# A change to a kernel

A Trainium2 kernel in Tile for eight cores. Each change is traced through the code before it is run; then its result is given, and at the end why.

## The inputs

From the reference program:

~~~python
kernel_name = 'mk_prb_d1_jaxref_r4_0bb327'
_drawn_inputs = setup_float32
def setup_float32(seed: int=0):
    np.random.seed(seed)
    _w = jnp.asarray
    def _L0_attn_setup():
        import jax, jax.numpy as jnp
        import numpy as np
        H = 16
        SEG = 512
        DIL = 8
        BLOCK_M = 64
        key = jax.random.key(0)
        k1, k2, k3 = jax.random.split(key, 3)
        B, M, D = (2, 2048, 256)
        x = jax.random.normal(k1, (B, M, D), dtype=jnp.float32)
        Wqkv = jax.random.normal(k2, (3 * D, D), dtype=jnp.float32) * 0.02
        Wout = jax.random.normal(k3, (D, D), dtype=jnp.float32) * 0.02
        return {'x': x, 'Wqkv': Wqkv, 'Wout': Wout}
    _L0_attn_in = _L0_attn_setup()
    def _L0_ffn_setup():
        import jax, jax.numpy as jnp
        import numpy as np
        HIDDEN = 256
        INTER = 1024
        key = jax.random.key(0)
        k1, k2, k3, k4, k5 = jax.random.split(key, 5)
        hidden_states = jax.random.normal(k1, (4, 512, HIDDEN), dtype=jnp.float32)
        W1 = jax.random.normal(k2, (HIDDEN, INTER), dtype=jnp.float32) * (1.0 / np.sqrt(HIDDEN))
        b1 = jax.random.normal(k3, (INTER,), dtype=jnp.float32) * 0.02
        W2 = jax.random.normal(k4, (INTER, HIDDEN), dtype=jnp.float32) * (1.0 / np.sqrt(INTER))
        b2 = jax.random.normal(k5, (HIDDEN,), dtype=jnp.float32) * 0.02
        return {'hidden_states': hidden_states, 'W1': W1, 'b1': b1, 'W2': W2, 'b2': b2}
    _L0_ffn_in = _L0_ffn_setup()
    _d = {'L0_attn_x': _L0_attn_in['x'], 'L0_attn_Wqkv': _L0_attn_in['Wqkv'], 'L0_attn_Wout': _L0_attn_in['Wout'], 'L0_ffn_W1': _L0_ffn_in['W1'], 'L0_ffn_b1': _L0_ffn_in['b1'], 'L0_ffn_W2': _L0_ffn_in['W2'], 'L0_ffn_b2': _L0_ffn_in['b2']}
    _x0 = _d['L0_attn_x']
    _d['L0_attn_x'] = jax.random.normal(jax.random.fold_in(jax.random.key(0), 1), (16, 1024, 256), dtype=_x0.dtype)
    del _x0
    return _d
def setup_float32(seed=0):
    import zlib
    import numpy as np
    out = dict(_drawn_inputs(seed))
    spreads = {}
    factors = {'L0_attn_Wqkv': 5.357, 'L0_attn_Wout': 5.332, 'L0_ffn_b1': 4.93, 'L0_ffn_b2': 3.541}
    for name, (base, spread) in spreads.items():
        noise = np.random.default_rng([zlib.crc32(name.encode()), seed]).standard_normal(out[name].shape)
        drawn = base * np.exp(spread * noise) if base else spread * noise
        out[name] = jnp.asarray(drawn.astype(out[name].dtype))
    for name, factor in factors.items():
        out[name] = (out[name] * factor).astype(out[name].dtype)
    return out
def setup_inputs():
    return {k: jnp.asarray(v).astype(jnp.bfloat16) for k, v in setup_float32(0).items()}
~~~

## The kernel

This version passes the check below.

~~~python
import numpy as np
import ml_dtypes
import concourse.bass as bass
import concourse.tile as tile
from concourse import mybir
from concourse.libnrt import ArmIdentity, get_dma_mask_from_physical
BF = mybir.dt.bfloat16
F32 = mybir.dt.float32
ACT = mybir.ActivationFunctionType
ALU = mybir.AluOpType
AX = mybir.AxisListType
NSEG = 4
NJ = 4
D = 256
INTER = 1024
PA = {ArmIdentity(k, n=128).logical: ArmIdentity(k, n=128).pa for k in range(128)}
ORDER = """
vbd:G warm:A bn_0_0:D bn_0_2:D rs_0_0:A wqt_0:P0 wqt_1:P1 xn_0_1:D rs_0_2:A xn_0_0:D wqe_1:A
xt_0_0:P2 xn_0_3:D xn_0_2:D wqe_0:A wqt_2:P3 bn_1_0:D xt_0_1:P1 xte_0_0:A b1t:P0 xte_0_1:A b1e:D
bn_1_2:D f1a_0_0:P2 wqe_2:A kk_0:P0 f1_0_6:P1 kke_0:A rs_1_0:G qq_0_1:P3 bn_2_0:D f1e_0_6:A
f1_0_0:P f1_0_2:P0 qqe_0_1:A f1_0_4:P1 f1e_0_0:A xn_1_3:G sc_0_1_0:P0 xn_1_1:D sc_0_1_1:P1
f1e_0_4:A f1_0_5:P3 xn_1_2:D xn_1_0:D f1e_0_2:A mx_0_1_0:D f1a_0_1:P2 rs_2_0:G xt_1:P1 f1e_0_5:A
qq_0_0:P0 xte_1:A mx_0_1_1:D rd_2_2:G f1_0_3:P3 f1_0_1:P xn_2_3:G qqe_0_0:A f1_1_1:P1 sb_0_1_0:D
f1e_0_1:A f1_1_5:P0 f1e_0_3:A xn_2_2:G f1_1_0:P2 sb_0_1_1:D f1e_1_1:A kk_1:P3 sc_0_0_1:P0
kke_1:A xn_2_1:G f1e_1_5:A f1_1_6:P1 bn_3_0:D f1e_1_0:A f1_1_2:P3 f1_1_4:P0 f1e_1_6:A xn_2_0:G
f1e_1_2:A sc_0_0_0:P1 f1e_1_4:D vv_0:P2 ex_0_1_0:A kb_1:G mx_0_0_1:D xt_2:P1 rd_2_1:G qq_1_0:P3
vve_0:A rs_3_0:G xte_2:A f1_1_7:P0 mx_0_0_0:D qq_1_1:P2 qqe_1_0:A f1_2_3:P1 sb_0_0_1:D xn_3_1:G
qqe_1_1:A qq_2_1:P3 f1e_2_3:A qq_2_0:P2 sb_0_0_0:D f1e_1_7:A xk_2:G sc_1_1_1:P0 qqe_2_0:A
kk_2:P1 xn_3_2:G vv_2:P0 qqe_2_1:A mx_1_1_1:D sc_1_1_0:P1 kke_2:A vve_2:A wot:P2 xn_3_3:G
ex_0_1_1:A f1_2_0:P3 mx_1_1_0:D f1_0_7:P1 woe:A f2_0_0_0:P0 rd_1_0:G sb_1_1_1:D f1e_0_7:A
f2_0_1_0:P kb_2:G ex_0_0_1:A f1_2_6:P2 xn_3_0:G sb_1_1_0:D f1_1_3:P1 f1e_2_0:A f2_0_1_1:P
f1e_2_6:A rd_1_1:G f1e_1_3:D sc_2_1_1:P0 sc_2_1_0:P1 ex_0_0_0:A xt_3:P3 rd_2_0:G mx_2_1_1:D
rd_3_3:G ad_0_1:P2 xte_3:A f1_2_5:P1 mx_2_1_0:D xk_1:G f2_0_0_1:P ln_0_1:A rd_3_2:G ad_0_0:P3
f1e_2_5:A sb_2_1_1:D f1_2_4:P2 rd_0_0:G ln_0_0:A an_0_0:P1 rd_2_3:G f1e_2_4:A sb_2_1_0:D
qq_3_1:P3 rd_1_3:G re_0_0:A f1_3_4:P2 rd_3_0:G qqe_3_1:A nm_0_0:D sc_1_0_1:P0 f1e_3_4:A xk_3:G
sc_1_0_0:P1 an_0_1:P3 mx_1_0_0:D re_0_1:A kk_3:P1 rd_0_3:G f2_0_2_0:P2 kke_3:A ex_1_1_1:A
f2_0_3_0:P rd_0_1:G mx_1_0_1:D f2_0_2_1:P kb_3:G ex_2_1_1:A f1_3_0:P1 rd_1_2:G nm_0_1:D
f2_0_3_1:P f1e_3_0:A rd_3_1:G sb_1_0_1:D op_0_1:P f1_2_2:P3 ex_1_1_0:A rd_0_2:G f1_3_1:P1
sb_1_0_0:D f1e_2_2:A op_0_0:P op_0_3:P op_0_2:P f1e_3_1:A fi_0_0:D vv_1:P3 ex_1_0_0:A
sc_2_0_0:P0 fi_0_1:D sc_2_0_1:P1 f2_1_0_0:P1 mx_2_0_0:D vve_1:A f2_1_0_1:P ex_1_0_1:A f1_2_1:P0
mx_2_0_1:D ad_1_1:P2 f1e_2_1:A ad_1_0:P3 f2_1_1_0:P ln_1_0:A sb_2_0_0:D qq_3_0:P0 re_1_0:A
f2_1_1_1:P ln_1_1:A sb_2_0_1:D an_1_0:P3 qqe_3_0:A f1_3_7:P2 re_1_1:A nm_1_0:D an_1_1:P0
f1e_3_7:A sc_3_1_1:P0 nm_1_1:D sc_3_1_0:P1 ex_2_0_0:A f2_1_2_0:P3 mx_3_1_0:D op_1_0:P f2_1_2_1:P
ex_2_1_0:A op_1_1:P mx_3_1_1:D f1_2_7:P2 ex_2_0_1:A f2_1_3_0:P fi_1_0:D f2_1_3_1:P f1e_2_7:A
sb_3_1_0:D ad_2_1:P0 ad_2_0:P1 an_2_1:P2 ln_2_0:A op_1_2:P sb_3_1_1:D op_1_3:P ln_2_1:A
f2_2_2_0:P1 re_2_1:A an_2_0:P0 fi_1_1:D sc_3_0_1:P1 re_2_0:A sc_3_0_0:P0 nm_2_1:D vv_3:P3
f2_2_2_1:P mx_3_0_0:D vve_3:A ex_3_1_0:A f1_3_2:P2 f2_2_0_0:P3 nm_2_0:D f1e_3_2:A f2_2_3_0:P
mx_3_0_1:D ex_3_1_1:A f2_2_3_1:P op_2_2:P f1_3_6:P0 sb_3_0_0:D op_2_3:P f1e_3_6:A ad_3_1:P2
fi_2_1:D f2_2_1_0:P ex_3_0_0:A op_2_1:P sb_3_0_1:D op_2_0:P f2_2_0_1:P ln_3_1:A f1_3_3:P0
ex_3_0_1:A f2_2_1_1:P f1e_3_3:D an_3_1:P1 re_3_1:A fi_2_0:D ad_3_0:P2 f1_3_5:P0 ln_3_0:A
nm_3_1:D an_3_0:P3 f1e_3_5:D re_3_0:A f2_3_2_0:P0 nm_3_0:D f2_3_2_1:P op_3_2:P f2_3_1_0:P2
fi_3_2:D f2_3_1_1:P op_3_1:P f2_3_3_0:P1 fi_3_1:D op_3_3:P f2_3_3_1:P f2_3_0_0:P1 fi_3_3:D
f2_3_0_1:P op_3_0:P fi_3_0:D
"""
PE_SUB = []
WARM = 7
F1_HALVES = [(0, 0), (0, 1)]
SPLIT = 2
STORES = """
own_0_0 own_0_1 own_0_2 own_0_3 recv_0 recv_1 recv_2 recv_3 own_1_0 own_1_1 recv_4 own_1_2
own_1_3 recv_5 recv_6 recv_7 own_2_2 own_2_3 recv_8 recv_9 own_2_0 own_2_1 recv_10 recv_11
own_3_2 own_3_1 recv_12 own_3_3 recv_13 own_3_0 recv_14 recv_15 recv_16
"""
PO_POOLS = "spsp"
def input_shard_spec():
    return {"L0_attn_x": (("core_a", "core_b", "hbm"), None, None)}
def kernel(tc, ins, outs):
    nc = tc.nc
    x, Wqkv, Wout = ins["L0_attn_x"], ins["L0_attn_Wqkv"], ins["L0_attn_Wout"]
    W1, b1, W2, b2 = ins["L0_ffn_W1"], ins["L0_ffn_b1"], ins["L0_ffn_W2"], ins["L0_ffn_b2"]
    out = outs[0]
    xv = x.rearrange("b t d -> (b t) d").rearrange("(s j p) d -> s p j d", s=NSEG, j=NJ, p=128)
    ov = out.rearrange("b t d -> (b t) d").rearrange(
        "(r s j p) d -> s j p r d", r=8, s=NSEG, j=NJ, p=128)
    ident_d = nc.inline_tensor(np.eye(128, dtype=ml_dtypes.bfloat16), name="ident_c")
    p = np.arange(128)
    mask_np = np.stack([((p // 16) % 2 == 0), ((p // 16) % 2 == 1)], axis=1).astype(np.float32)
    mask_d = nc.inline_tensor(mask_np, name="mask_c")
    with (
        tc.sbuf_pool(name="const", bufs=1) as cp,
        tc.sbuf_pool(name="persist", bufs=1) as pp,
        tc.sbuf_pool(name="work", bufs=2) as wp,
        tc.psum_pool(name="ps_sc", bufs=1) as ps_sc,
        tc.psum_pool(name="ps_p", bufs=1) as ps_p,
    ):
        xs = [pp.tile([128, NJ, D], BF, name=f"x{s}") for s in range(NSEG)]
        ident = cp.tile([128, 128], BF, name="ident")
        mask = cp.tile([128, 2], F32, name="mask")
        wqkv_raw = cp.tile([128, 6, D], BF, name="wqkv_raw")
        wout_raw = cp.tile([128, 2, D], BF, name="wout_raw")
        w1 = cp.tile([128, 2, INTER], BF, name="w1")
        w2 = cp.tile([128, 8, D], BF, name="w2")
        b1r = cp.tile([8, 128], BF, name="b1r")
        b2b = cp.tile([128, D], BF, name="b2b")
        wqkv_v = Wqkv.rearrange("(c p) d -> p c d", p=128)
        nc.sync.dma_start(out=xs[0][:, 0:2], in_=xv[0][:, 0:2])
        nc.scalar.dma_start(out=xs[0][:, 2:4], in_=xv[0][:, 2:4])
        nc.sync.dma_start(out=wqkv_raw[:, 0:2], in_=wqkv_v[:, 0:2])
        nc.scalar.dma_start(out=ident[:], in_=ident_d[:, :])
        for e in (2, 4):
            nc.sync.dma_start(out=wqkv_raw[:, e:e + 2], in_=wqkv_v[:, e:e + 2])
        nc.sync.dma_start(out=xs[1][:], in_=xv[1])
        nc.sync.dma_start(out=b1r[:], in_=b1.rearrange("(c p) -> c p", p=128))
        nc.sync.dma_start(out=mask[:], in_=mask_d[:, :])
        w1_v = W1.rearrange("(c p) i -> p c i", p=128)
        for i in (0, 512):
            nc.sync.dma_start(out=w1[:, :, i:i + 512], in_=w1_v[:, :, i:i + 512])
        nc.sync.dma_start(out=xs[2][:], in_=xv[2])
        nc.sync.dma_start(out=xs[3][:], in_=xv[3])
        nc.sync.dma_start(out=wout_raw[:], in_=Wout.rearrange("(c p) d -> p c d", p=128))
        nc.sync.dma_start(out=w2[:], in_=W2.rearrange("(c p) d -> p c d", p=128))
        nc.sync.dma_start(out=b2b[:], in_=b2[:].partition_broadcast(128))
        vbd = pp.tile([128, NSEG, 8, 32], BF, name="vbd")
        wqkvT = cp.tile([128, 2, 3 * D], BF, name="wqkvT")
        woutT = cp.tile([128, 2, D], BF, name="woutT")
        b1T = cp.tile([128, 8], F32, name="b1T")
        rx = pp.tile([128, NSEG, 7, NJ, D], BF, name="rx")
        def per_seg(pool, shape, dt, name):
            return [pool.tile(shape, dt, name=f"{name}{s}") for s in range(NSEG)]
        sts = per_seg(pp, [128, NJ, 6], F32, "st")
        mvs = per_seg(pp, [128, NJ, 2], F32, "mv")
        lnvs = per_seg(pp, [128, NJ], F32, "lnv")
        rstds = per_seg(pp, [128, NJ], F32, "rstd")
        xns = per_seg(pp, [128, NJ, D], BF, "xn")
        xnTs = per_seg(pp, [128, 2, 512], BF, "xnT")
        qTs = per_seg(pp, [128, 2, 512], BF, "qT")
        kbds = per_seg(pp, [128, 2, 2, 64], BF, "kbd")
        xbs = per_seg(pp, [128, NJ, D], F32, "xb")
        hTs = per_seg(pp, [128, 8, 512], BF, "hT")
        atTs = qTs
        ofs = xns
        live = {}
        czs = [pp.tile([128, 4, 32], BF, name=f"cz{k}") for k in range(2)] if PE_SUB else []
        wz = xns[NSEG - 1][:].rearrange("p a b -> p (a b)")[:, 0:512]
        mhalf = cp.tile([128, NJ], F32, name="mhalf")
        eps_ln = cp.tile([128, 1], F32, name="eps_ln")
        eps_den = cp.tile([128, 1], F32, name="eps_den")
        onesbd = cp.tile([128, 32], BF, name="onesbd")
        ws = per_seg(pp, [128, 8, 512], BF, "w")
        sds = [pp.tile([128, 1024], BF, name=f"sd{k}") for k in range(4 if PE_SUB else 5)]
        sds.append(wqkv_raw[:].rearrange("p a b -> p (a b)")[:, 0:1024])
        free_sd = list(range(len(sds)))
        def wtile(s):
            return ws[s]
        E = mybir.EngineType
        by_letter = {"P": nc.tensor, "A": nc.scalar, "D": nc.vector, "G": nc.gpsimd}
        banks = [ps_p.tile([128, 512], F32, name=f"p{k}") for k in range(4)]
        scs = [ps_sc.tile([128, 2, 512], F32, name=f"sc{k}") for k in range(2)]
        slot = [0]
        def bank(shape, dt):
            t = banks[slot[0]][:] if dt is F32 else banks[slot[0]][:].bitcast(dt)
            t = t[:, 0:int(np.prod(shape[1:]))]
            return t if len(shape) == 2 else t.rearrange("p (a b) -> p a b", a=shape[1])
        def copy(eng, dst, src):
            (nc.scalar.copy if eng is nc.scalar else nc.vector.tensor_copy)(dst, src)
        def xk(s, dc):
            return xnTs[s][:, dc].rearrange("p (k e) -> p k e", e=8)[:, :, 0]
        def u_warm(eng):
            nc.scalar.preload_act_table_set("natural_log_exp_and_others")
        def u_vbd(eng):
            nc.gpsimd.memset(vbd[:], 0.0)
            nc.gpsimd.memset(onesbd[:], 0.0)
            nc.gpsimd.memset(onesbd[0:64, 0:16], 1.0)
            nc.gpsimd.memset(onesbd[64:128, 16:32], 1.0)
            if PE_SUB:
                for cz in czs:
                    nc.gpsimd.memset(cz[:], 0.0)
        def u_wqt(eng, part):
            e0, e1 = ((0, 2), (2, 4), (4, 6))[part]
            pt = live["wq", part] = bank([128, 2, (e1 - e0) * 128], BF)
            for dc in range(2):
                for ec in range(e0, e1):
                    nc.tensor.transpose(pt[:, dc, (ec - e0) * 128:(ec - e0 + 1) * 128],
                                        wqkv_raw[:, ec, dc * 128:(dc + 1) * 128], ident[:])
        def u_wqe(eng, part):
            e0, e1 = ((0, 2), (2, 4), (4, 6))[part]
            copy(eng, wqkvT[:, :, e0 * 128:e1 * 128], live["wq", part][:])
        def u_b1t(eng):
            live["b1"] = bank([128, 8], BF)
            nc.tensor.transpose(live["b1"][:], b1r[:], ident[0:8, 0:8])
        def u_b1e(eng):
            copy(eng, b1T[:], live["b1"][:])
        def u_wot(eng):
            pt = live["wo"] = bank([128, 2, D], BF)
            for dc in range(2):
                for ec in range(2):
                    nc.tensor.transpose(pt[:, dc, ec * 128:(ec + 1) * 128],
                                        wout_raw[:, ec, dc * 128:(dc + 1) * 128], ident[:])
        def u_woe(eng):
            copy(eng, woutT[:], live["wo"][:])
        def u_bn(eng, s, a):
            b = a + 2 if s < 2 else NJ
            for j in range(a, b):
                nc.vector.bn_stats(sts[s][:, j, :], xs[s][:, j, :])
            for j in range(a, b):
                nc.vector.bn_aggr(mvs[s][:, j, :], sts[s][:, j, :])
        def u_rs(eng, s, a):
            b = a + 2 if s == 0 else NJ
            if eng is nc.scalar:
                nc.scalar.activation(lnvs[s][:, a:b], mvs[s][:, a:b, 1], ACT.Ln, bias=eps_ln[:])
                nc.scalar.activation(rstds[s][:, a:b], lnvs[s][:, a:b], ACT.Exp, scale=-0.5)
            else:
                nc.gpsimd.tensor_scalar(lnvs[s][:, a:b], mvs[s][:, a:b, 1], 1e-5, None, ALU.add)
                nc.gpsimd.tensor_tensor(rstds[s][:, a:b], lnvs[s][:, a:b], mhalf[:, a:b], ALU.pow)
        def u_xn(eng, s, j):
            eng.tensor_scalar(xns[s][:, j, :], xs[s][:, j, :], mvs[s][:, j, 0:1],
                              rstds[s][:, j:j + 1], ALU.subtract, ALU.mult)
        def u_rd(eng, s, j):
            nc.gpsimd.tensor_tensor(xbs[s][:, j, :], xs[s][:, j, :], b2b[:], ALU.add)
        def u_xt(eng, s, h=None):
            j0, j1 = (0, NJ) if h is None else (2 * h, 2 * h + 2)
            pt = live["xt", s, h] = bank([128, 2, (j1 - j0) * 128], BF)
            for j in range(j0, j1):
                for dc in range(2):
                    nc.tensor.transpose(pt[:, dc, (j - j0) * 128:(j - j0 + 1) * 128],
                                        xns[s][:, j, dc * 128:(dc + 1) * 128], ident[:])
        def u_xte(eng, s, h=None):
            dst = xnTs[s][:] if h is None else xnTs[s][:, :, h * 256:(h + 1) * 256]
            copy(eng, dst, live["xt", s, h][:])
        def u_kk(eng, s):
            pk = live["kk", s] = bank([128, 2, 64], F32)
            for c in range(2):
                for dc in range(2):
                    nc.tensor.matmul(pk[:, c, :], wqkvT[:, dc, D + c * 128:D + (c + 1) * 128],
                                     xk(s, dc), start=(dc == 0), stop=(dc == 1))
        def u_kke(eng, s):
            pk = live["kk", s]
            if s > 0:
                kr = live["kr", s] = wp.tile([128, 2, 64], BF, name="kr")
                copy(eng, kr[:], pk[:])
                return
            for h2 in range(2):
                if eng is nc.scalar:
                    eng.activation(kbds[s][:, :, h2, :], pk[:], ACT.Copy, scale=mask[:, h2:h2 + 1])
                else:
                    eng.tensor_scalar(kbds[s][:, :, h2, :], pk[:], mask[:, h2:h2 + 1], None, ALU.mult)
        def u_kb(eng, s):
            nc.gpsimd.tensor_tensor(kbds[s][:], live["kr", s][:].unsqueeze(2).broadcast_to([128, 2, 2, 64]),
                                    mask[:].unsqueeze(1).unsqueeze(3).broadcast_to([128, 2, 2, 64]), ALU.mult)
        def u_qq(eng, s, c):
            pq = live["qq", s, c] = bank([128, 512], F32)
            for dc in range(2):
                nc.tensor.matmul(pq[:], wqkvT[:, dc, c * 128:(c + 1) * 128], xnTs[s][:, dc, :],
                                 start=(dc == 0), stop=(dc == 1))
        def u_qqe(eng, s, c):
            copy(eng, qTs[s][:, c, :], live["qq", s, c][:])
        def u_xk(eng, s):
            live["xk", s] = wp.tile([128, 2, 128], BF, name="xk")
            for h2 in range(2):
                eng.tensor_copy(live["xk", s][:, :, 64 * h2:64 * h2 + 64],
                                xnTs[s][:].rearrange("p c (k e) -> p c k e", e=8)[:, :, :, 0])
        def u_vv(eng, s):
            pv = live["vv", s] = bank([128, 8, 32], F32)
            for dc in range(2):
                if s > 0:
                    nc.tensor.matmul(pv[:].rearrange("p a b -> p (a b)"), live["xk", s][:, dc, :],
                                     wqkvT[:, dc, 2 * D:3 * D], start=(dc == 0), stop=(dc == 1))
                    continue
                for h2 in range(2):
                    nc.tensor.matmul(pv[64 * h2:64 * h2 + 64].rearrange("p a b -> p (a b)"), xk(s, dc),
                                     wqkvT[:, dc, 2 * D:3 * D], start=(dc == 0), stop=(dc == 1))
        def u_vve(eng, s):
            pv = live["vv", s]
            copy(eng, vbd[0:64, s, :, 0:16], pv[0:64, :, 0:16])
            copy(eng, vbd[64:128, s, :, 16:32], pv[64:128, :, 16:32])
        def blocks(sc):
            return sc[:].rearrange("p h (n m) -> p (h n) m", m=64)
        def u_sc(eng, s, c, h):
            sc = live["sc", s, c, h] = scs[slot[0]]
            for k in range(2):
                rows = slice(64 * h + 32 * k, 64 * h + 32 * k + 32)
                nc.tensor.matmul(sc[:, k, :], kbds[s][rows, c].rearrange("p a b -> p (a b)"),
                                 qTs[s][rows, c, :], start=True, stop=(s, c, h) not in PE_SUB)
        def u_mx(eng, s, c, h):
            if (s, c, h) in PE_SUB:
                cm = live["mx", s, c, h] = czs[PE_SUB.index((s, c, h)) % 2]
                dst = cm[:, 2 * h:2 * h + 2, 0:8]
                src = live["sc", s, c, h][:].rearrange("p h (n m) -> p h n m", m=64)
            else:
                cm = live["mx", s, c, h] = wp.tile([128, 16], F32, name="cm", bufs=4)
                dst, src = cm[:], blocks(live["sc", s, c, h])
            nc.vector.tensor_reduce(dst, src, AX.X, ALU.max)
        def u_ct(eng, s, c, h):
            pt = live["ct", s, c, h] = bank([128, 128], BF)
            nc.tensor.transpose(pt[:], live["mx", s, c, h][:].rearrange("p a b -> p (a b)"), ident[:])
        def u_cte(eng, s, c, h):
            cT = live["cT", s, c, h] = wp.tile([128, 128], BF, name="cT", bufs=2)
            rows = slice(64 * h, 64 * h + 64)
            copy(eng, cT[rows, :], live["ct", s, c, h][rows, :])
        def u_cs(eng, s, c, h):
            for k in range(2):
                rows = slice(64 * h + 32 * k, 64 * h + 32 * k + 32)
                nc.tensor.matmul(live["sc", s, c, h][:, k, :], live["cT", s, c, h][rows, :], ind[rows, :],
                                 start=False, stop=True)
        def u_sb(eng, s, c, h):
            live["sd", s, c, h] = free_sd.pop(0)
            sd = live["sb", s, c, h] = sds[live["sd", s, c, h]]
            nc.vector.tensor_tensor(sd[:, 0:1024].rearrange("p (n m) -> p n m", m=64), blocks(live["sc", s, c, h]),
                                    live["mx", s, c, h][:].unsqueeze(2).broadcast_to([128, 16, 64]),
                                    ALU.subtract)
        def u_ex(eng, s, c, h):
            g = c * 4 + 2 * h
            src = (live["sc", s, c, h][:].rearrange("p k m -> p (k m)") if (s, c, h) in PE_SUB
                   else live["sb", s, c, h][:, 0:1024])
            nc.scalar.activation(wtile(s)[:, g:g + 2, :].rearrange("p a b -> p (a b)"), src, ACT.Exp, scale=0.25)
            if (s, c, h) not in PE_SUB:
                free_sd.append(live["sd", s, c, h])
        def u_an(eng, s, c):
            pn = live["an", s, c] = bank([128, 512], F32)
            for k in range(4):
                nc.tensor.matmul(pn[32 * k:32 * k + 32, :], vbd[:, s, 4 * c + k, :], wtile(s)[:, 4 * c + k, :],
                                 start=True, stop=True)
        def u_ad(eng, s, c):
            pd = live["ad", s, c] = bank([128, 512], F32)
            for k in range(4):
                nc.tensor.matmul(pd[32 * k:32 * k + 32, :], onesbd[:], wtile(s)[:, 4 * c + k, :],
                                 start=True, stop=True)
        def u_ln(eng, s, c):
            rec = live["re", s, c] = wp.tile([128, 512], F32, name="rec", bufs=3)
            nc.scalar.activation(rec[:], live["ad", s, c][:], ACT.Ln, bias=eps_den[:])
        def u_re(eng, s, c):
            rec = live["re", s, c]
            nc.scalar.activation(rec[:], rec[:], ACT.Exp, scale=-1.0)
        def u_nm(eng, s, c):
            nc.vector.tensor_tensor(atTs[s][:, c, :], live["an", s, c][:], live["re", s, c][:], ALU.mult)
        def f1_part(s, i, cols):
            for dc in range(2):
                nc.tensor.matmul(live["f1", s, i][:, cols], w1[:, dc, i * 128:(i + 1) * 128], xnTs[s][:, dc, cols],
                                 start=(dc == 0), stop=(dc == 1))
        def u_f1a(eng, s, i):
            live["f1", s, i] = bank([128, 512], F32)
            f1_part(s, i, slice(0, 256))
        def u_f1(eng, s, i):
            if (s, i) in F1_HALVES:
                f1_part(s, i, slice(256, 512))
                return
            live["f1", s, i] = bank([128, 512], F32)
            f1_part(s, i, slice(0, 512))
        def u_f1e(eng, s, i):
            ph = live["f1", s, i]
            if eng is nc.scalar:
                eng.activation(hTs[s][:, i, :], ph[:], ACT.Relu, bias=b1T[:, i:i + 1])
            else:
                eng.tensor_scalar(hTs[s][:, i, :], ph[:], b1T[:, i:i + 1], 0.0, ALU.add, ALU.max)
        def alone(s, j):
            return s == NSEG - 1
        def po(s, j):
            if alone(s, j):
                return live["po", s, j]
            return live["po", s, j // 2][:, j % 2, :]
        def group(s, j, n_mm):
            key = ("grp", s, j if alone(s, j) else j // 2)
            units_left = live.get(key, 3 if alone(s, j) else 6)
            first = key not in live
            live[key] = units_left - 1
            return [(first and k == 0, units_left == 1 and k == n_mm - 1) for k in range(n_mm)]
        def u_f2(eng, s, j, half):
            if half == 0 and alone(s, j):
                live["po", s, j] = (scs[slot[0]][:, 0, 0:D] if PO_POOLS[j] == "s"
                                    else bank([128, D], F32)[:])
            elif half == 0 and j % 2 == 0:
                live["po", s, j // 2] = bank([128, 2, D], F32)
            for k, (start, stop) in enumerate(group(s, j, 4)):
                i = 4 * half + k
                nc.tensor.matmul(po(s, j), hTs[s][:, i, j * 128:(j + 1) * 128], w2[:, i, :],
                                 start=start, stop=stop)
        def u_op(eng, s, j):
            for dc, (start, stop) in enumerate(group(s, j, 2)):
                nc.tensor.matmul(po(s, j), atTs[s][:, dc, j * 128:(j + 1) * 128], woutT[:, dc, :],
                                 start=start, stop=stop)
        def u_fi(eng, s, j):
            if s == NSEG - 1:
                nc.vector.tensor_tensor(ofs[s][:, j, :], po(s, j), xbs[s][:, j, :], ALU.add)
            else:
                js = slice(j * 2, j * 2 + 2)
                nc.vector.tensor_tensor(ofs[s][:, js, :], live["po", s, j][:], xbs[s][:, js, :], ALU.add)
        units = {k[2:]: f for k, f in list(locals().items()) if k.startswith("u_")}
        done = []
        with tc.manual_schedule(engines={E.PE, E.Activation, E.DVE, E.Pool}):
            nc.vector.memset(wz, 0.0)
            nc.gpsimd.memset(mhalf[:], -0.5)
            nc.gpsimd.memset(eps_ln[:], 1e-5)
            nc.gpsimd.memset(eps_den[:], 1e-10)
            pz = scs[0]
            def keep_warm(n):
                for k in range(n):
                    nc.tensor.matmul(pz[:, k % 2, :], wz[:, 0:128], wz, start=True, stop=True)
            keep_warm(WARM)
            for unit in ORDER.split():
                name, letter = unit.split(":")
                letter, slot[0] = letter[0], int(letter[1:] or 0)
                kind, *idx = name.split("_")
                units[kind](by_letter[letter], *map(int, idx))
                if name == "xt_0_1":
                    keep_warm(1)
                if kind == "fi":
                    done.append(tuple(map(int, idx)))
        pieces = []
        for n, (s, j) in enumerate(done):
            cuts = SPLIT if n == len(done) - 1 else 1
            for a in [j] if s == NSEG - 1 else [2 * j, 2 * j + 1]:
                for q in range(cuts):
                    pieces.append((s, a, q * 128 // cuts, (q + 1) * 128 // cuts))
        with tc.collective(replica_groups=[list(range(8))], shared_outs=[rx[:]], sems=len(pieces)) as cc:
            for arm in tc.SwitchCoreId([mybir.EngineType.Pool, mybir.EngineType.SP], n=128):
                r = arm.logical % 8
                base = arm.logical - r
                me = PA[arm.logical]
                if r == 0:
                    total = 0
                    for q in range(1, 8):
                        total += bin(get_dma_mask_from_physical(PA[base + q].phys, me.phys)).count("1")
                    cc.wait_entry_barrier(synchronizes=[rx[:]])
                    for store in STORES.split():
                        kind, *idx = store.split("_")
                        if kind == "own":
                            s, j = map(int, idx)
                            nc.sync.dma_start(out=ov[s, j][:, 0], in_=ofs[s][:, j])
                            continue
                        k = int(idx[0])
                        s, j, p0, p1 = pieces[k]
                        cc.wait_inc(cc.sems[k], total, acquire=[rx[p0:p1, s, :, j]])
                        nc.sync.dma_start(out=ov[s, j][p0:p1, 1:8], in_=rx[p0:p1, s, :, j])
                else:
                    dst = PA[base]
                    for k, (s, j, p0, p1) in enumerate(pieces):
                        cc.remote_dma(rx[p0:p1, s, r - 1, j], ofs[s][p0:p1, j], remote_sem=cc.sems[k],
                                      pid=dst.pnc, routing_id=dst.rid,
                                      dma_engine_mask=get_dma_mask_from_physical(me.phys, dst.phys))
~~~

## The check

Each version is built for the chip and then run in the instruction-level simulator with its race detector on. The run must end, and the outputs must be finite and agree with the reference within bounds. A version can fail by a data race, a semaphore race, a deadlock, NaN or inf, wrong values, a read of memory that it has not written, or a refusal by the build. The simulator fills memory that was never written with NaN and refuses most reads of bytes that still belong to an earlier tile. Tile gives a tile its slot at its first write; tiles of one tag take their slots in the order in which the code first writes them, while other ready work may be reordered; a deadlock over slots is found when the kernel is built. The race detector takes semaphore waits and drains, with what follows from them, as order. Queue order serves between TensorE's matmuls and transposes, except in the row-tile case below; on another engine it does not order a compute instruction's write after an earlier compute instruction's read, whatever the distance. It also counts as data races, when nothing orders them, two engines on one PSUM bank and 32-partition quadrant, reads included; two matmuls from different row tiles of one tiling mode into one bank and quadrant; and two Pool instructions in which different Q7 cores both read or both write the same 16 partitions, the cores being counted from each operand's start partition. A wait on an engine's compute instruction covers its earlier compute instructions. Most reads of SBUF or PSUM bytes last written under another tensor's name are refused, padding included.

## Change 1, to the kernel above

~~~diff
--- before.py
+++ after.py
@@ -15,51 +15,51 @@
 INTER = 1024
 PA = {ArmIdentity(k, n=128).logical: ArmIdentity(k, n=128).pa for k in range(128)}
 ORDER = """
-vbd:G warm:A bn_0_0:D bn_0_2:D rs_0_0:A wqt_0:P0 wqt_1:P1 xn_0_1:D rs_0_2:A xn_0_0:D wqe_1:A
-xt_0_0:P2 xn_0_3:D xn_0_2:D wqe_0:A wqt_2:P3 bn_1_0:D xt_0_1:P1 xte_0_0:A b1t:P0 xte_0_1:A b1e:D
-bn_1_2:D f1a_0_0:P2 wqe_2:A kk_0:P0 f1_0_6:P1 kke_0:A rs_1_0:G qq_0_1:P3 bn_2_0:D f1e_0_6:A
-f1_0_0:P f1_0_2:P0 qqe_0_1:A f1_0_4:P1 f1e_0_0:A xn_1_3:G sc_0_1_0:P0 xn_1_1:D sc_0_1_1:P1
-f1e_0_4:A f1_0_5:P3 xn_1_2:D xn_1_0:D f1e_0_2:A mx_0_1_0:D f1a_0_1:P2 rs_2_0:G xt_1:P1 f1e_0_5:A
-qq_0_0:P0 xte_1:A mx_0_1_1:D rd_2_2:G f1_0_3:P3 f1_0_1:P xn_2_3:G qqe_0_0:A f1_1_1:P1 sb_0_1_0:D
-f1e_0_1:A f1_1_5:P0 f1e_0_3:A xn_2_2:G f1_1_0:P2 sb_0_1_1:D f1e_1_1:A kk_1:P3 sc_0_0_1:P0
-kke_1:A xn_2_1:G f1e_1_5:A f1_1_6:P1 bn_3_0:D f1e_1_0:A f1_1_2:P3 f1_1_4:P0 f1e_1_6:A xn_2_0:G
-f1e_1_2:A sc_0_0_0:P1 f1e_1_4:D vv_0:P2 ex_0_1_0:A kb_1:G mx_0_0_1:D xt_2:P1 rd_2_1:G qq_1_0:P3
-vve_0:A rs_3_0:G xte_2:A f1_1_7:P0 mx_0_0_0:D qq_1_1:P2 qqe_1_0:A f1_2_3:P1 sb_0_0_1:D xn_3_1:G
-qqe_1_1:A qq_2_1:P3 f1e_2_3:A qq_2_0:P2 sb_0_0_0:D f1e_1_7:A xk_2:G sc_1_1_1:P0 qqe_2_0:A
-kk_2:P1 xn_3_2:G vv_2:P0 qqe_2_1:A mx_1_1_1:D sc_1_1_0:P1 kke_2:A vve_2:A wot:P2 xn_3_3:G
-ex_0_1_1:A f1_2_0:P3 mx_1_1_0:D f1_0_7:P1 woe:A f2_0_0_0:P0 rd_1_0:G sb_1_1_1:D f1e_0_7:A
-f2_0_1_0:P kb_2:G ex_0_0_1:A f1_2_6:P2 xn_3_0:G sb_1_1_0:D f1_1_3:P1 f1e_2_0:A f2_0_1_1:P
-f1e_2_6:A rd_1_1:G f1e_1_3:D sc_2_1_1:P0 sc_2_1_0:P1 ex_0_0_0:A xt_3:P3 rd_2_0:G mx_2_1_1:D
-rd_3_3:G ad_0_1:P2 xte_3:A f1_2_5:P1 mx_2_1_0:D xk_1:G f2_0_0_1:P ln_0_1:A rd_3_2:G ad_0_0:P3
-f1e_2_5:A sb_2_1_1:D f1_2_4:P2 rd_0_0:G ln_0_0:A an_0_0:P1 rd_2_3:G f1e_2_4:A sb_2_1_0:D
-qq_3_1:P3 rd_1_3:G re_0_0:A f1_3_4:P2 rd_3_0:G qqe_3_1:A nm_0_0:D sc_1_0_1:P0 f1e_3_4:A xk_3:G
-sc_1_0_0:P1 an_0_1:P3 mx_1_0_0:D re_0_1:A kk_3:P1 rd_0_3:G f2_0_2_0:P2 kke_3:A ex_1_1_1:A
-f2_0_3_0:P rd_0_1:G mx_1_0_1:D f2_0_2_1:P kb_3:G ex_2_1_1:A f1_3_0:P1 rd_1_2:G nm_0_1:D
-f2_0_3_1:P f1e_3_0:A rd_3_1:G sb_1_0_1:D op_0_1:P f1_2_2:P3 ex_1_1_0:A rd_0_2:G f1_3_1:P1
-sb_1_0_0:D f1e_2_2:A op_0_0:P op_0_3:P op_0_2:P f1e_3_1:A fi_0_0:D vv_1:P3 ex_1_0_0:A
-sc_2_0_0:P0 fi_0_1:D sc_2_0_1:P1 f2_1_0_0:P1 mx_2_0_0:D vve_1:A f2_1_0_1:P ex_1_0_1:A f1_2_1:P0
-mx_2_0_1:D ad_1_1:P2 f1e_2_1:A ad_1_0:P3 f2_1_1_0:P ln_1_0:A sb_2_0_0:D qq_3_0:P0 re_1_0:A
-f2_1_1_1:P ln_1_1:A sb_2_0_1:D an_1_0:P3 qqe_3_0:A f1_3_7:P2 re_1_1:A nm_1_0:D an_1_1:P0
-f1e_3_7:A sc_3_1_1:P0 nm_1_1:D sc_3_1_0:P1 ex_2_0_0:A f2_1_2_0:P3 mx_3_1_0:D op_1_0:P f2_1_2_1:P
-ex_2_1_0:A op_1_1:P mx_3_1_1:D f1_2_7:P2 ex_2_0_1:A f2_1_3_0:P fi_1_0:D f2_1_3_1:P f1e_2_7:A
-sb_3_1_0:D ad_2_1:P0 ad_2_0:P1 an_2_1:P2 ln_2_0:A op_1_2:P sb_3_1_1:D op_1_3:P ln_2_1:A
-f2_2_2_0:P1 re_2_1:A an_2_0:P0 fi_1_1:D sc_3_0_1:P1 re_2_0:A sc_3_0_0:P0 nm_2_1:D vv_3:P3
-f2_2_2_1:P mx_3_0_0:D vve_3:A ex_3_1_0:A f1_3_2:P2 f2_2_0_0:P3 nm_2_0:D f1e_3_2:A f2_2_3_0:P
-mx_3_0_1:D ex_3_1_1:A f2_2_3_1:P op_2_2:P f1_3_6:P0 sb_3_0_0:D op_2_3:P f1e_3_6:A ad_3_1:P2
-fi_2_1:D f2_2_1_0:P ex_3_0_0:A op_2_1:P sb_3_0_1:D op_2_0:P f2_2_0_1:P ln_3_1:A f1_3_3:P0
-ex_3_0_1:A f2_2_1_1:P f1e_3_3:D an_3_1:P1 re_3_1:A fi_2_0:D ad_3_0:P2 f1_3_5:P0 ln_3_0:A
-nm_3_1:D an_3_0:P3 f1e_3_5:D re_3_0:A f2_3_2_0:P0 nm_3_0:D f2_3_2_1:P op_3_2:P f2_3_1_0:P2
-fi_3_2:D f2_3_1_1:P op_3_1:P f2_3_3_0:P1 fi_3_1:D op_3_3:P f2_3_3_1:P f2_3_0_0:P1 fi_3_3:D
-f2_3_0_1:P op_3_0:P fi_3_0:D
+vbd:G warm:A bn_0_0:D bn_0_2:D rs_0_0:A wqt_1:P0 xn_0_1:D wqt_0:P1 rs_0_2:A xn_0_0:D wqe_1:A
+xt_0_0:P2 xn_0_3:D xn_0_2:D wqe_0:A bn_1_0:D xt_0_1:P3 xte_0_0:A wqt_2:P0 b1t:P1 xte_0_1:A b1e:D
+f1a_0_1:P2 bn_1_2:D wqe_2:A kk_0:P1 f1_0_5:P3 kke_0:A f1_0_1:P rs_1_0:G bn_2_0:D f1_0_3:P0
+f1e_0_5:A qq_0_0:P1 f1e_0_1:A wot:P3 xn_1_1:G f1e_0_3:A qq_0_1:P2 bn_3_0:D rs_2_0:A f1a_0_0:P0
+qqe_0_1:A f1_0_0:P xn_2_2:G qqe_0_0:A sc_0_1_0:P0 sc_0_1_1:P1 f1e_0_0:A xn_2_1:D vv_0:P2
+xn_2_0:D xn_1_3:G f1_0_2:P1 xn_2_3:D woe:A mx_0_1_0:D xt_2:P0 vve_0:A f1e_0_2:A f1_0_6:P3
+xn_1_0:G mx_0_1_1:D xte_2:A f1_0_4:P2 f1_0_7:P1 xn_1_2:G f1e_0_6:A sb_0_1_0:D qq_2_1:P0
+f1e_0_7:A qq_2_0:P3 f1e_0_4:A rs_3_0:G sb_0_1_1:D xt_1:P1 qqe_2_1:A f1_2_7:P2 xte_1:A rd_0_0:G
+qqe_2_0:D sc_0_0_1:P0 sc_0_0_0:P1 kk_2:P0 xn_3_2:G f1e_2_7:A mx_0_0_1:D kk_1:P1 f1_1_2:P3
+kke_1:A ex_0_1_1:A qq_1_1:P2 kke_2:D rd_2_3:G mx_0_0_0:D f1_2_3:P1 qqe_1_1:A kb_1:G f1_2_0:P0
+f1e_1_2:A kb_2:G f2_0_0_0:P2 sb_0_0_1:D f1e_2_3:A xn_3_1:G qq_1_0:P3 f1e_2_0:A f1_1_7:P1
+sb_0_0_0:D ex_0_1_0:A rd_2_0:G sc_2_1_1:P0 f2_0_1_0:P rd_0_1:G mx_2_1_1:D f1e_1_7:A f1_1_1:P0
+xn_3_0:G qqe_1_0:A sc_2_1_0:P1 ex_0_0_1:A f1e_1_1:D ad_0_1:P1 f2_0_0_1:P sb_2_1_1:D xn_3_3:G
+ex_0_0_0:A f1_1_6:P3 f1_2_6:P0 mx_2_1_0:D rd_2_1:G f1e_1_6:A sc_1_0_0:P0 f1e_2_6:A xk_2:G
+xt_3:P3 mx_1_0_0:D ln_0_1:A rd_3_1:G f1_2_4:P0 xte_3:A rd_1_3:G ad_0_0:P1 sb_2_1_0:D f2_0_1_1:P
+rd_0_2:G f1e_2_4:A f1_3_7:P3 xk_3:G ln_0_0:A sb_1_0_0:D f1_2_2:P0 re_0_1:A rd_2_2:G an_0_1:P1
+f1e_2_2:A sc_2_0_0:P1 nm_0_1:D rd_1_0:G sc_2_0_1:P0 f1e_3_7:A an_0_0:P0 mx_2_0_0:D rd_0_3:G
+f2_0_2_0:P1 re_0_0:A rd_1_2:G qq_3_1:P3 ex_2_1_0:A nm_0_0:D xk_1:G f2_0_3_0:P mx_2_0_1:D
+qqe_3_1:A f2_0_3_1:P rd_3_0:G ex_2_1_1:A f1_1_0:P0 rd_3_3:G sb_2_0_0:D f1_2_1:P3 rd_1_1:G
+f1e_1_0:A op_0_2:P op_0_1:P f1e_2_1:A sb_2_0_1:D kk_3:P0 op_0_3:P kke_3:A op_0_0:P ex_2_0_0:A
+f2_0_2_1:P kb_3:G fi_0_0:D f1_3_4:P3 rd_3_2:G ex_2_0_1:A fi_0_1:D sc_1_1_1:P1 sc_3_1_0:P0
+ad_2_1:P0 mx_3_1_0:D f1e_3_4:A vv_2:P2 qq_3_0:P1 ln_2_1:A f1_2_5:P3 mx_1_1_1:D qqe_3_0:A
+f1_3_5:P0 f1e_2_5:A f1_1_5:P1 sb_3_1_0:D f1e_3_5:A f2_2_2_0:P3 vve_2:A f2_2_2_1:P f1e_1_5:A
+sb_1_1_1:D ad_2_0:P0 re_2_1:A an_2_1:P2 an_2_0:P1 ln_2_0:A nm_2_1:D sc_1_0_1:P0 sc_1_1_0:P1
+re_2_0:A f1_1_3:P0 mx_1_0_1:D f1_1_4:P2 f1e_1_3:A f2_2_3_0:P nm_2_0:D ex_1_1_1:A f2_2_0_0:P0
+mx_1_1_0:D vv_1:P1 f2_2_0_1:P vve_1:A f1e_1_4:A f2_2_1_0:P sb_1_0_1:D op_2_0:P ex_1_0_0:A
+op_2_3:P op_2_1:P sb_1_1_0:D f2_2_1_1:P ex_1_0_1:A f2_2_3_1:P fi_2_0:D op_2_2:P ex_1_1_0:A
+sc_3_0_0:P0 fi_2_1:D sc_3_1_1:P1 ad_1_0:P1 an_1_0:P2 mx_3_1_1:D ln_1_0:A an_1_1:P0 ad_1_1:P3
+f2_1_2_0:P1 ln_1_1:A sb_3_1_1:D f2_1_3_0:P re_1_0:A f2_1_0_0:P3 re_1_1:A nm_1_0:D f2_1_1_0:P
+ex_3_1_1:A nm_1_1:D sc_3_0_1:P1 f1_3_2:P2 ex_3_1_0:A mx_3_0_1:D op_1_3:P f2_1_3_1:P f1e_3_2:A
+mx_3_0_0:D op_1_2:P ad_3_1:P0 vv_3:P2 ln_3_1:A f2_1_2_1:P sb_3_0_1:D vve_3:A op_1_0:P re_3_1:A
+f1_3_6:P0 fi_1_1:D f1_3_1:P2 f1e_3_6:A f2_1_1_1:P sb_3_0_0:D ex_3_0_1:A f1_3_0:P1 f2_1_0_1:P
+f1e_3_0:D ex_3_0_0:A op_1_1:P f1_3_3:P0 fi_1_0:D f1e_3_1:A ad_3_0:P1 f1e_3_3:D an_3_0:P3
+ln_3_0:A an_3_1:P2 f2_3_0_0:P1 nm_3_1:D re_3_0:A f2_3_3_0:P0 nm_3_0:D f2_3_0_1:P op_3_0:P
+f2_3_3_1:P fi_3_0:D op_3_3:P f2_3_2_0:P0 fi_3_3:D f2_3_1_0:P1 op_3_1:P op_3_2:P f2_3_2_1:P
+f2_3_1_1:P fi_3_2:D fi_3_1:D
 """
 PE_SUB = []
 WARM = 7
 F1_HALVES = [(0, 0), (0, 1)]
 SPLIT = 2
 STORES = """
-own_0_0 own_0_1 own_0_2 own_0_3 recv_0 recv_1 recv_2 recv_3 own_1_0 own_1_1 recv_4 own_1_2
-own_1_3 recv_5 recv_6 recv_7 own_2_2 own_2_3 recv_8 recv_9 own_2_0 own_2_1 recv_10 recv_11
-own_3_2 own_3_1 recv_12 own_3_3 recv_13 own_3_0 recv_14 recv_15 recv_16
+own_0_0 own_0_1 own_0_2 own_0_3 recv_0 recv_1 recv_2 recv_3 own_2_0 own_2_1 own_2_2 own_2_3
+recv_4 recv_5 recv_6 recv_7 own_1_2 own_1_3 recv_8 own_1_0 own_1_1 recv_9 recv_10 recv_11
+own_3_0 own_3_3 recv_12 own_3_2 recv_13 own_3_1 recv_14 recv_15 recv_16
 """
 PO_POOLS = "spsp"
 def input_shard_spec():
@@ -226,7 +226,7 @@
         def u_kke(eng, s):
             pk = live["kk", s]
             if s > 0:
-                kr = live["kr", s] = wp.tile([128, 2, 64], BF, name="kr")
+                kr = live["kr", s] = xns[s][:, 1, 0:128].rearrange("p (a b) -> p a b", a=2)
                 copy(eng, kr[:], pk[:])
                 return
             for h2 in range(2):
@@ -245,7 +245,7 @@
         def u_qqe(eng, s, c):
             copy(eng, qTs[s][:, c, :], live["qq", s, c][:])
         def u_xk(eng, s):
-            live["xk", s] = wp.tile([128, 2, 128], BF, name="xk")
+            live["xk", s] = xns[s][:, 0, :].rearrange("p (a b) -> p a b", a=2)
             for h2 in range(2):
                 eng.tensor_copy(live["xk", s][:, :, 64 * h2:64 * h2 + 64],
                                 xnTs[s][:].rearrange("p c (k e) -> p c k e", e=8)[:, :, :, 0])
~~~

### Trace

1. The hunks, in order.
   - ORDER: a new permutation of the units. It moves PSUM banks p0..p3 and scs[0..1], the engines of some units (among them rs_2_0 to ScalarE; kke_2 and qqe_2_0 to VectorE), and the order of segments (0, 2, 1, 3).
   - STORES: new order of own/recv, indexing `pieces` and `cc.sems`.
   - `u_kke`: `kr` moves from the work pool to `xns[s][:, 1, 0:128]`.
   - `u_xk`: `xk` moves from the work pool to `xns[s][:, 0, :]`.

2. Banks, opening. `bank()` hands out a raw view with no rotation, so a unit that takes a bank before its evacuation is listed would destroy data. First trips: wqt_1 p0, wqt_0 p1, wqe_1 frees p0, xt_0_0 p2, wqe_0 frees p1, xt_0_1 p3, xte_0_0 frees p2, wqt_2 p0, b1t p1, xte_0_1 frees p3, b1e frees p1. Then f1a_0_1 p2, wqe_2 frees p0, kk_0 p1, f1_0_5 p3, kke_0 frees p1, f1_0_1 completes p2, f1_0_3 p0, f1e_0_5 frees p3, qq_0_0 p1, f1e_0_1 frees p2, wot p3, f1e_0_3 frees p0, qq_0_1 p2, f1a_0_0 p0, qqe_0_1 frees p2, f1_0_0 completes p0, qqe_0_0 frees p1, f1e_0_0 frees p0. No bank is retaken early, and neither split f1 pair has its bank taken in between.

3. Next stretch. vv_0 p2, f1_0_2 p1, woe frees p3, xt_2 p0, vve_0 frees p2, f1e_0_2 frees p1, f1_0_6 p3, xte_2 frees p0, f1_0_4 p2, f1_0_7 p1, f1e_0_6 frees p3, qq_2_1 p0, f1e_0_7 frees p1, qq_2_0 p3, f1e_0_4 frees p2, xt_1 p1, qqe_2_1 frees p0, f1_2_7 p2, xte_1 frees p1, qqe_2_0 frees p3, kk_2 p0, f1e_2_7 frees p2, kk_1 p1, f1_1_2 p3, kke_1 frees p1, qq_1_1 p2, kke_2 frees p0, f1_2_3 p1, qqe_1_1 frees p2, f1_2_0 p0, f1e_1_2 frees p3. Clean.

4. Middle. f2_0_0_0 takes p2 until fi_0_0. In that span p0, p1 and p3 alternate: qq_1_0 p3, f1_1_7 p1, f1_1_1 p0, ad_0_1 p1 after f1e_1_7, f1_1_6 p3 after qqe_1_0, f1_2_6 p0 after f1e_1_1, xt_3 p3 after f1e_1_6, f1_2_4 p0, ad_0_0 p1 after ln_0_1, f1_3_7 p3 after xte_3, f1_2_2 p0, an_0_1 p1 after ln_0_0, an_0_0 p0 after f1e_2_2, f2_0_2_0 p1 after nm_0_1, qq_3_1 p3 after f1e_3_7. f1_1_0 takes p0 after nm_0_0, f1_2_1 p3 after qqe_3_1, kk_3 p0 after f1e_1_0, f1_3_4 p3 after f1e_2_1. Nothing takes p2 or p1 before fi_0_0 and fi_0_1.

5. Later. ad_2_1 p0 (kke_3 done), vv_2 p2, qq_3_0 p1, f1_2_5 p3 (f1e_3_4 done), f1_3_5 p0 (ln_2_1 done), f1_1_5 p1 (qqe_3_0 done), f2_2_2_0 p3 (f1e_2_5 done), ad_2_0 p0, an_2_1 p2 (vve_2 done), an_2_0 p1 (f1e_1_5 done), f1_1_3 p0, f1_1_4 p2, f2_2_0_0 p0, vv_1 p1 (nm_2_0 done). After fi_2_0 and fi_2_1: ad_1_0 p1, an_1_0 p2 (f1e_1_4 done), an_1_1 p0, ad_1_1 p3, f2_1_2_0 p1 (ln_1_0 done), f2_1_0_0 p3 (ln_1_1 done), f1_3_2 p2, ad_3_1 p0, vv_3 p2, f1_3_6 p0, f1_3_1 p2, f1_3_0 p1 after fi_1_1, f1_3_3 p0, ad_3_0 p1 after f1e_3_0, an_3_0 p3 after fi_1_0, an_3_1 p2 after f1e_3_1, f2_3_3_0 p0 after f1e_3_3, f2_3_1_0 p1 after ln_3_0. Clean to the end.

6. Score banks. Each `scs` slot is retaken only after the `sb` of its holder. Slot 0: 0_1_0, 0_0_1, 2_1_1, 1_0_0, 2_0_1, 3_1_0, 1_0_1, 3_0_0, then the po of (3,2). Slot 1: 0_1_1, 0_0_0, 2_1_0, 2_0_0, 1_1_1, 1_1_0, 3_1_1, 3_0_1, then the po of (3,0). For instance sc_1_0_0 follows sb_2_1_1, and f2_3_0_0 follows sb_3_0_1. The two row tiles of one unit write `sc[:, k, :]`, separate banks. VectorE reads lie between these reuses.

7. Operands. Are any consumed before production? f2_0_0_0 needs f1e_0_0..3, all earlier; f2_0_0_1 needs 4..7, earlier. f2_2_2_0 and f2_2_2_1 need f1e_2_0..7, the last being f1e_2_5, just before. f2_1_2_0 needs 0..3 with f1e_1_3 done, and f2_1_3_1 needs 4..7 with f1e_1_4 done. f2_3_0_0 comes after f1e_3_3. ad_0_1 follows both ex_0_1_x; ad_1_1 follows ex_1_1_0; ad_3_0 follows ex_3_0_0. an_s follows vve_s for every s. Each kb_s precedes its scores. nm overwrites qTs only after both scores of its c. All 16 rd units precede their fi.

8. Accumulation groups. For segments 0..2 `units_left` starts at 6 and `first` gives one start flag per bank. Pair (0,0): f2_0_0_0, f2_0_1_0, f2_0_0_1, f2_0_1_1, op_0_1, op_0_0, then fi. Pair (2,1): f2_2_2_0, 2_2_1, 2_3_0, op_2_3, f2_2_3_1, op_2_2, then fi. Pair (1,0): f2_1_0_0, 1_1_0, op_1_0, f2_1_1_1, 1_0_1, op_1_1, then fi. The even half-0 unit comes first everywhere, so `live["po"]` exists and one start clears the bank's bits. The Trainium skill's PSUM page says a matmul without the first flag overwrites where bits are clear, so the odd j begins correctly. Segment 3 has three units per j, half 0 first.

9. Can `kr` in `xns[s][:, 1, 0:128]` destroy live data? Its former bytes are read only by xt_s; kke_s depends on kk_s, which reads xnTs filled by xte_s after xt_s. Next writer there is fi_s. For s=2, kb_2 reads kr long before fi_2_0; for s=1 and s=3 likewise. The view is [128,2,64] bf16, and `kr[:]` and `unsqueeze(2)` work on an access pattern as they do on `pk`. SBUF output from ScalarE or VectorE and a Pool read are legal. The name stays xn{s}, so no foreign-name read arises.

10. Same for `xk` in `xns[s][:, 0, :]`: 256 elements split 2 by 128, both 64-column halves written by u_xk, so vv_s reads 256 written elements. It does not overlap kr, which sits in j=1. xk_1, xk_2, xk_3 follow xte_1, xte_2, xte_3; vv_2 precedes fi_2_0, vv_1 precedes fi_1_0, vv_3 precedes fi_3_0. Pool writes over Pool writes (xn_1_0 then xk_1) start at partition 0 with the same cores, and the chain through xt and xte orders them. As accesses of one tile, the remaining hazards are ones Tile tracks.

11. `wz` aliases xns[3] too. keep_warm is last called after xt_0_1; xn_3_1 and xn_3_0 come much later. Closed.

12. Slots. cm has four buffers and at most two or three are live; rec has three, at most two live. sd has six, and outstanding sb never exceeds three, so `free_sd.pop(0)` is never empty. Slot 5 is wqkv_raw, first taken by sb_2_1_0, after all wqt. Pool use falls, so space is no issue.

13. Engines. rs_2_0 on ScalarE uses `b = NJ` for s=2, after bn_2_0 covered 0..3, with Ln and Exp of the preloaded set. kke_2 on VectorE is a plain tensor_copy from PSUM.

14. Output. done order: (0,0),(0,1),(2,0),(2,1),(1,1),(1,0),(3,0),(3,3),(3,2),(3,1). Pieces 0..3 are segment 0, 4..7 segment 2, 8..9 segment 1 j 2,3, 10..11 j 0,1, 12..14 single, 15..16 the halves of (3,1): 17. STORES names 16 own and recv_0..16 once each, so every row is stored. Senders and receiver index the same list; their waits form no cycle.

15. Every unit's producers precede it in the list, so in-order engine queues cannot wait in a circle. The riskiest access is the xk/kr write into xns[s]; it closes because xt_s and xte_s lie before it and vv_s and kb_s before fi_s. No fault was found; the forecast is a pass.

Verdict before the run: it passes the check (chance of passing: 92 in 100).

### Result

The version passed the check.

## Why change 1 passed

A near version deadlocked:

~~~text
concourse.bass_interp.DeadlockException: Deadlock detected!
Tile xk_552 (needed by I-553, InstTensorCopy from kernel.py::250) is waiting for a slot of tag 'xk' (without tag= or offset=, a tile's tag is its name) of pool 'work' (bufs=2); all of that tag's slots are held by xk_480, xk_513.
If the tiles on a line above must be live at the same time, raise bufs= for their tag or give some of them another tag.
Core 0, ins I-554, InstTensorCopy from kernel.py::250 deadlocked waiting for instruction I-553, InstTensorCopy from kernel.py::250 to start in instruction I-554
[cut]
~~~

From that version to this one:

~~~diff
--- before.py
+++ after.py
@@ -227,5 +227,5 @@
             pk = live["kk", s]
             if s > 0:
-                kr = live["kr", s] = wp.tile([128, 2, 64], BF, name="kr")
+                kr = live["kr", s] = xns[s][:, 1, 0:128].rearrange("p (a b) -> p a b", a=2)
                 copy(eng, kr[:], pk[:])
                 return
@@ -246,5 +246,5 @@
             copy(eng, qTs[s][:, c, :], live["qq", s, c][:])
         def u_xk(eng, s):
-            live["xk", s] = wp.tile([128, 2, 128], BF, name="xk")
+            live["xk", s] = xns[s][:, 0, :].rearrange("p (a b) -> p a b", a=2)
             for h2 in range(2):
                 eng.tensor_copy(live["xk", s][:, :, 64 * h2:64 * h2 + 64],
~~~

The place that could most easily have broken is `u_xk`. The new ORDER lists `xk_2:G`, `xk_3:G`, `xk_1:G`, all before `vv_2:P2`, the first unit that reads any of them. Three copies are therefore live at once.

The near version, with the same ORDER, took them from pool 'work' (bufs=2). Its message shows xk_552 waiting for a slot while xk_480 and xk_513 hold both; `u_xk` runs three times in all and first writes xk_2, then xk_3, then xk_1, so these are xk_1, xk_2 and xk_3. The cycle, traced in the code: `xk_1` waits for `vv_2` to release a slot. TensorE issues `sc_3_1_0` before `vv_2`. That unit reads `kbds[3]`, written by `kb_3:G`, which stands behind `xk_1` on Pool.

Here `live["xk", s] = xns[s][:, 0, :].rearrange(...)` needs no slot, as each segment has its own bytes. They are free: `xt_s` has read them before `xte_s` fills the `xnTs[s]` that `u_xk` reads, and `vv_s` reads xk before `fi` overwrites `ofs[s]`, the same tile.

The kernel before the change was safe with two slots: it lists `vv_2` before `xk_1` and `xk_3`. The deciding rule, slots granted at first write and held until released, is Tile's, applied when the kernel is built; the message confirms it.

On a chip. No chip run of this version is shown, and a pass in the simulator leaves that open.

The trace in hindsight. The forecast was right. Steps 9 and 10 decided it, with the bank and slot counts of steps 2 to 6 and 12; recounted, these hold, including 17 pieces, 16 rd units and at most three outstanding sb.

Step 15 is false as an inference: "Every unit's producers precede it in the list, so in-order engine queues cannot wait in a circle". The near version has the same list and deadlocked, because slot releases count too. Step 12 counts the remaining tags, cm and rec, so the conclusion stands here. What the xk edit prevents went unnamed.

The pass settles the aliasing in xns and the bank reuse for the simulator only.

To carry over. When units are reordered on manually scheduled engines, count the tiles of each tag written before the first reader releases one, and follow that reader's engine queue back for a unit behind the waiting write. When a slot is replaced by reused bytes, check the old reader and the next writer.
